# A change to a kernel

A Trainium2 kernel in raw Bass. Each change is traced through the code before it is run; then its result is given, and at the end why.

## The inputs

From the reference program:

~~~python
kernel_name = 'mk_perceiver_d2_seqx_r8_2aa58b'
~~~

The reference program's inputs, by name, type and shape:

~~~text
x: float32 [8, 32, 512]
ctx_4096: float32 [8, 512, 512]
mask_1x1xSxS2_ff0: float32 [1, 1, 32, 512]
L0_xattn_Wq: float32 [512, 4096]
L0_xattn_Wk: float32 [512, 1024]
L0_xattn_Wv: float32 [512, 1024]
L0_xattn_Wo: float32 [4096, 512]
L0_xattn_q_norm_w: float32 [128]
L0_xattn_k_norm_w: float32 [128]
L0_attn_up_w: float32 [128, 512]
L0_attn_gate_w: float32 [128, 512]
L0_attn_local_point: float32 [128]
L0_attn_local_approx_output: float32 [512, 128]
L0_attn_fuse_weight: float32 [512, 128, 6]
L0_attn_discount_factor: float32 [6]
L0_attn_ffn_gate_w: float32 [1248, 512]
L0_attn_ffn_up_w: float32 [1248, 512]
L0_attn_ffn_down_w: float32 [512, 1248]
L0_ffn_w1q: float32 [1376, 128]
L0_ffn_a1: float32 [2, 512]
L0_ffn_b1: float32 [1376, 2]
L0_ffn_w3q: float32 [1376, 128]
L0_ffn_a3: float32 [2, 512]
L0_ffn_b3: float32 [1376, 2]
L0_ffn_w2q: float32 [512, 344]
L0_ffn_a2: float32 [2, 1376]
L0_ffn_b2: float32 [512, 2]
L1_xattn_Wq: float32 [4096, 512]
L1_xattn_Wk: float32 [1024, 512]
L1_xattn_Wv: float32 [1024, 512]
L1_xattn_Wo: float32 [512, 4096]
L1_xattn_q_norm_w: float32 [128]
L1_xattn_k_norm_w: float32 [128]
L1_attn_Wq: float32 [512, 512]
L1_attn_Wk: float32 [128, 512]
L1_attn_Wv: float32 [128, 512]
L1_attn_Wo: float32 [512, 512]
L1_ffn_gate_w: float32 [16, 512]
L1_ffn_w_gate_up: float32 [16, 256, 512]
L1_ffn_w_down: float32 [16, 512, 128]
L1_ffn_shared_w_gate_up: float32 [1024, 512]
L1_ffn_shared_w_down: float32 [512, 512]
~~~

## The kernel

This version passes the check below. Parts that the changes do not touch are left out, as marked.

~~~python
from contextlib import ExitStack
import numpy as np
import concourse.bass as bass
from concourse import mybir
ALU = mybir.AluOpType
ACT = mybir.ActivationFunctionType
AX = mybir.AxisListType
F32 = mybir.dt.float32
F32R = mybir.dt.float32r
P = 128
B, SEQ, D = 8, 32, 512
TOK = B * SEQ
TT = TOK // P
BT = P // SEQ
DC = D // P
CTX = 512
CT = CTX // P
HEADS, KVH, HD = 32, 8, 128
GROUP = HEADS // KVH
UNIT_H = 4
# ... lines 21 to 25 left out
def need(eng, sem, value):
    if isinstance(value, int) and value <= 0:
        return
    eng.wait_ge(sem, value)
def mm3(nc, out, a, b, start, stop):
    nc.tensor.matmul(out, a[0], b[1], start=start, stop=False)
    nc.tensor.matmul(out, a[0], b[0], start=False, stop=False)
    return nc.tensor.matmul(out, a[1], b[0], start=False, stop=stop)
def as_f32(ap):
    return ap.bitcast(F32)
# ... lines 36 to 42 left out
class Space:
    def __init__(self, nc, ctx, tag):
        self.nc, self.ctx, self.tag = nc, ctx, tag
    def sb(self, name, shape, dt=F32):
        return self.ctx.enter_context(self.nc.sbuf_tensor(f"{self.tag}_{name}", shape, dt))
    def pair(self, name, shape):
        return self.sb(name + "_hi", shape, F32R), self.sb(name + "_lo", shape, F32R)
    def twins(self, name, shape):
        at = self.nc.sbuf_base
# ... lines 52 to 54 left out
    def ps(self, name, banks=1):
        return self.ctx.enter_context(self.nc.psum_tensor(f"{self.tag}_{name}", [P, 512 * banks], F32))
    def sem(self, name):
        sem = self.nc.alloc_semaphore(f"{self.tag}_{name}")
        SEMAPHORES.append(sem)
        return sem
class LayerNormT:
    def __init__(self, nc, s, x, ident, xT, banks, xn=None):
        self.nc, self.x, self.ident, self.xT, self.banks = nc, x, ident, xT, banks
# ... lines 64 to 75 left out
    def vector(self, dve, between=None):
        nc = self.nc
        for t in range(TT):
            nc.vector.bn_stats(self.stats[:, t, :], self.x[:, t, :]).then_inc(self.stats_done, 1)
        for t in range(TT):
            dve.wait_ge(self.stats_done, t + 1)
            nc.vector.bn_aggr(self.mv[:, t, :], self.stats[:, t, :]).then_inc(self.mv_done, 1)
        dve.wait_ge(self.rstd_done, 1)
        for t in range(TT):
            nc.vector.tensor_scalar(self.xn[:, t, :], self.x[:, t, :], self.mv[:, t, 0:1],
                                    self.rstd[:, t, 1:2], ALU.subtract, ALU.mult).then_inc(self.normed, 1)
        if between is not None:
            between()
        for t in range(TT):
            dve.wait_ge(self.hi_ready, t + 1)
            nc.vector.tensor_tensor(self.xT[1][:, :, t * P:(t + 1) * P],
                                    self.banks[t][:, :].rearrange("p (c k) -> p c k", c=DC),
                                    as_f32(self.xT[0][:, :, t * P:(t + 1) * P]),
                                    ALU.subtract).then_inc(self.lo_ready, 1)
# ... lines 95 to 123 left out
        self.loaded = [s.sem(f"{name}_loaded{i}") for i in range(2)]
# ... lines 125 to 129 left out
    def make_hi(self, act, pair, slot, used, per_tile, width=None):
# ... lines 131 to 135 left out
    def make_lo(self, dve, pair, slot, width=None):
# ... lines 137 to 143 left out
    def tile(self, slot):
        return self.split[0][:, slot, :], self.split[1][:, slot, :]
# ... lines 146 to 152 left out
def cross_attention(nc, tag, g, w, eps, latents_as_keys):
    latents = latents_as_keys
    with ExitStack() as outer:
        so = Space(nc, outer, tag)
        qT = so.sb("qT", [P, B, HEADS, SEQ])
# ... lines 158 to 171 left out
        self.nc, self.src = nc, src
        self.raw, lo = s.twins("cT_lo", [P, CT, DC * P])
        self.split = s.sb("cT_hi", [P, CT, DC * P], F32R), lo
        self.loaded = [s.sem(f"ctx_loaded{k}") for k in range(CT)]
# ... lines 176 to 195 left out
        self.nc, self.src, self.wkv, self.wkv_raw = nc, src, wkv, wkv_raw
        self.loaded = [s.sem(f"wo_loaded{i}") for i in range(self.RING)]
        self.hi_ready = s.sem("wo_hi")
        self.lo_ready = s.sem("wo_lo")
    def tile(self, n):
        return tuple(h[:, self.PLACES[n % self.RING], :] for h in self.wkv)
# ... lines 202 to 212 left out
def queries(nc, tag, g, w, eps, wkv, wkv_raw, qT, mask, klatT, context):
    x, ident = g["x"], g["ident"]
# ... lines 215 to 220 left out
    with ExitStack() as ctx:
        s = Space(nc, ctx, tag)
        xT = s.pair("xT", [P, DC, TOK])
# ... lines 224 to 226 left out
        ln = LayerNormT(nc, s, x, ident, xT, tbank, xn[:, 0:TT, :])
# ... lines 228 to 235 left out
        small_loaded = s.sem("small_loaded")
# ... lines 237 to 255 left out
        with nc.Block() as block:
# ... lines 257 to 292 left out
            def _(pe):
# ... lines 294 to 320 left out
                if vl is not None:
                    pe.wait_ge(wkv_lo, 8)
                    for j in range(NL):
                        half, t = divmod(j, TT)
# ... lines 325 to 327 left out
                    for j in range(2 * TT):
                        half, t = divmod(j, TT)
# ... lines 330 to 337 left out
            def _(act):
# ... lines 339 to 344 left out
                def place_latents(j):
                    half, t = divmod(j, TT)
# ... lines 347 to 383 left out
                if NL:
                    for j in range(2 * TT):
                        half, t = divmod(j, TT)
# ... lines 387 to 395 left out
            def _(dve):
# ... lines 397 to 402 left out
                def heads(ap):
# ... lines 404 to 440 left out
def attend(nc, tag, g, w, eps, wkv, qT, mask, klatT, vlat, context, wo):
    ident = g["ident"]
    tail = klatT is not None
    KEYS = CTX + (SEQ if tail else 0)
    with ExitStack() as ctx:
        s = Space(nc, ctx, tag)
        kT = (s.sb("kT_hi", [P, 2, UNIT_H, CTX], F32R),
# ... lines 448 to 457 left out
        sm = s.sb("sm", [P, 2, CTX]) if mask is not None else None
# ... lines 459 to 463 left out
        pT = s.sb("pT", [P, 2, CT + 1, P])
        on = s.sb("on", [P, 2, HD])
# ... lines 466 to 469 left out
        sbank = s.ps("sbank", 2)
        ptbank = s.ps("ptbank")
        obank = s.ps("obank")
# ... lines 473 to 490 left out
        s_done = s.sem("s_done")
# ... lines 492 to 496 left out
        o_done = s.sem("o_done")
        r_inv = s.sem("r_inv")
        o_normed = s.sem("o_normed")
# ... lines 500 to 511 left out
        def parts(b, hf):
# ... lines 513 to 515 left out
        with nc.Block() as block:
# ... lines 517 to 573 left out
            def _(pe):
# ... lines 575 to 650 left out
                def finish():
                    at = (B - 1) * SEQ
# ... lines 653 to 673 left out
            def _(act):
# ... lines 675 to 680 left out
                def exponential(a, k, bank):
                    act.wait_ge(m_done, a + 1)
                    need(act, pt_done, a - 1)
                    src = sm[:, k % 2, :] if mask is not None else bank[:, 0:KEYS]
# ... lines 685 to 710 left out
            def _(dve):
# ... lines 712 to 791 left out
                def finish():
# ... lines 793 to 799 left out
                    for pair in range(0, UNIT_H, 2):
                        for k in (pair, pair + 1):
                            pt_copy(LAST + k, k, ptbanks[k % 2], scores[k % 2])
                        for k in (pair, pair + 1):
                            dve.wait_ge(p_ready, LAST + k + 1)
                            inverse_sum(k)
                            if k + 2 < UNIT_H:
                                dve.wait_ge(s_done, LAST + k + 3)
# ... lines 808 to 813 left out
def project_out(nc, tag, g, w, oT, wo):
# ... lines 815 to 817 left out
    with ExitStack() as ctx:
        s = Space(nc, ctx, tag)
        o = s.pair("o", [P, 2, GROUP, TOK])
        ybank = [s.ps(f"ybank{t}") for t in range(TT)]
        o_hi = s.sem("o_hi")
        o_lo = s.sem("o_lo")
# ... lines 824 to 829 left out
        with nc.Block() as block:
# ... lines 831 to 836 left out
            def _(act):
                for n in range(NW):
                    need(act, used, n - 1)
                    nc.scalar.activation(split_of(o[0], n), heads_of(n), ACT.Copy).then_inc(o_hi, 1)
# ... lines 841 to 843 left out
            def _(dve):
                for n in range(NW):
                    dve.wait_ge(o_hi, n + 1)
                    nc.vector.tensor_tensor(split_of(o[1], n), heads_of(n), as_f32(split_of(o[0], n)),
                                            ALU.subtract).then_inc(o_lo, 1)
# ... lines 849 to 851 left out
                for t in range(TT):
                    nc.vector.tensor_tensor(x[:, t, :], x[:, t, :], ybank[t][:], ALU.add).then_inc(added, 1)
                dve.wait_ge(added, TT)
            @block.tensor
            def _(pe):
                for n in range(NW):
                    pe.wait_ge(o_lo, n + 1)
# ... lines 859 to 867 left out
class GatedTiles:
# ... lines 869 to 871 left out
    def __init__(self, nc, s, xT, tiles):
        self.nc, self.xT, self.tiles = nc, xT, tiles
# ... lines 874 to 881 left out
        self.ybank = [s.ps(f"ybank{i}") for i in range(TT)]
        self.loaded = [s.sem(f"loaded{i}") for i in range(self.RING)]
# ... lines 884 to 894 left out
    def load(self, sp, src, f, k):
        need(sp, self.dn_lo_sem, f - self.RING + 1)
        sp.dma_start(self.stage[:, k, :], src).then_inc(self.loaded[k], 16)
    def gu_hi(self, act, f, i, k):
        act.wait_ge(self.loaded[k], i * 16 + 16)
        need(act, self.gu_done_sem, f - 1)
        self.nc.scalar.activation(self.gu[0][:, k % 2, :], self.stage[:, k, :self.GU],
                                  ACT.Copy).then_inc(self.gu_hi_sem, 1)
    def gu_lo(self, dve, f, k):
        dve.wait_ge(self.gu_hi_sem, f + 1)
        self.nc.vector.tensor_tensor(self.gu[1][:, k % 2, :], self.stage[:, k, :self.GU],
                                     as_f32(self.gu[0][:, k % 2, :]), ALU.subtract).then_inc(self.gu_lo_sem, 1)
    def scalar(self, act, f, i, k, last):
# ... lines 908 to 914 left out
        nc.scalar.activation(self.dn[0][:, h, :], self.stage[:, k, self.GU:], ACT.Copy).then_inc(self.dn_hi_sem, 1)
        act.wait_ge(self.a_done_sem, f + 1)
        nc.scalar.activation(self.act[0][:, h, :], self.a[:, h, :], ACT.Copy).then_inc(self.act_hi_sem, 1)
    def vector(self, dve, f, k, last, combine=None):
        nc, h = self.nc, k % 2
        if not last:
            self.gu_lo(dve, f + 1, (k + 1) % self.RING)
        dve.wait_ge(self.silu_done_sem, f + 1)
        need(dve, self.act_hi_sem, f - 1)
        if combine is None:
            nc.vector.tensor_tensor(self.a[:, h, :], self.sg[:, h, :], self.gubank[h][:, TOK:2 * TOK],
                                    ALU.mult).then_inc(self.a_done_sem, 1)
        else:
            bank, sem, value, before = combine
            nc.vector.tensor_tensor(self.raw[:], self.sg[:, h, :], self.gubank[h][:, TOK:2 * TOK],
                                    ALU.mult).then_inc(self.a_raw_sem, 1)
            dve.wait_ge(sem, value)
            dve.wait_ge(self.a_raw_sem, before + 1)
            nc.vector.tensor_tensor(self.a[:, h, :], self.raw[:], bank, ALU.mult).then_inc(self.a_done_sem, 1)
        dve.wait_ge(self.dn_hi_sem, f + 1)
        nc.vector.tensor_tensor(self.dn[1][:, h, :], self.stage[:, k, self.GU:], as_f32(self.dn[0][:, h, :]),
                                ALU.subtract).then_inc(self.dn_lo_sem, 1)
        dve.wait_ge(self.act_hi_sem, f + 1)
        nc.vector.tensor_tensor(self.act[1][:, h, :], self.a[:, h, :], as_f32(self.act[0][:, h, :]),
                                ALU.subtract).then_inc(self.act_lo_sem, 1)
    def gate_up(self, pe, f, k):
# ... lines 941 to 943 left out
        for part in range(2):
            for c in range(DC):
                at = (part * DC + c) * P
# ... lines 947 to 958 left out
def split_tile(nc, act=None, dve=None, dst=None, src=None, hi_done=None, lo_done=None):
    if act is not None:
        nc.scalar.activation(dst[0], src, ACT.Copy).then_inc(hi_done, 1)
    else:
        nc.vector.tensor_tensor(dst[1], src, as_f32(dst[0]), ALU.subtract).then_inc(lo_done, 1)
def mixer(nc, tag, g, a):
    x, ident = g["x"], g["ident"]
    NF = a["mix_ffn"].shape[0]
    NT = TAYLOR + 1
    with ExitStack() as ctx:
        s = Space(nc, ctx, tag)
        xT = s.pair("xT", [P, DC, TOK])
        tbank = [s.ps(f"tbank{i}") for i in range(2)]
        ln = LayerNormT(nc, s, x, ident, xT, tbank)
# ... lines 973 to 1001 left out
        with nc.Block() as block:
# ... lines 1003 to 1035 left out
            def _(pe):
                ln.tensor(pe)
                ln.wait_ready(pe)
                pe.wait_ge(pw_lo, 1)
                for part in range(2):
                    for c in range(DC):
                        at = (part * DC + c) * P
# ... lines 1043 to 1059 left out
            def _(act):
                act.wait_ge(w_loaded, 48)
                split_tile(nc, act=act, dst=(pw[0][:], pw[1][:]), src=praw[:], hi_done=pw_hi)
                nc.scalar.activation(factor[:], disc[:], ACT.Exp, scale=-1.0).then_inc(factor_done, 1)
# ... lines 1064 to 1066 left out
                nc.scalar.activation(term[:, 0, :], mbank[:, TOK:2 * TOK], ACT.Copy).then_inc(m_read, 1)
# ... lines 1068 to 1076 left out
            def _(dve):
# ... lines 1078 to 1082 left out
                nc.vector.tensor_scalar(delta[:], mbank[:, 0:TOK], point[:, 0:1], None,
                                        ALU.subtract).then_inc(m_read, 1)
# ... lines 1085 to 1092 left out
                for t in range(TT):
                    dve.wait_ge(t_done, t + 1)
                    nc.vector.tensor_tensor(x[:, t, :], x[:, t, :], G.ybank[t][:], ALU.add).then_inc(added, 1)
# ... lines 1096 to 1100 left out
def lora_ffn(nc, tag, g, a):
    x, ident = g["x"], g["ident"]
    with ExitStack() as ctx:
        s = Space(nc, ctx, tag)
        xT = s.pair("xT", [P, DC, TOK])
        tbank = [s.ps(f"tbank{i}") for i in range(2)]
        ln = LayerNormT(nc, s, x, ident, xT, tbank)
# ... lines 1108 to 1126 left out
        ybank = [s.ps(f"ybank{i}") for i in range(TT)]
# ... lines 1128 to 1130 left out
        small_loaded = s.sem("small_loaded")
# ... lines 1132 to 1141 left out
        y_done, added = s.sem("y_done"), s.sem("added")
        with nc.Block() as block:
            @block.sync
            def _(sp):
                sp.dma_start(araw[:], a["lora_a"]).then_inc(a_loaded, 16)
                sp.dma_start(graw[:], a["lora_g"]).then_inc(g_loaded, 16)
                sp.dma_start(bw[:], a["lora_b"]).then_inc(small_loaded, 16)
                sp.dma_start(a2[:], a["lora_a2"]).then_inc(small_loaded, 16)
                sp.dma_start(b2[:], a["lora_b2"]).then_inc(small_loaded, 16)
# ... lines 1151 to 1155 left out
            def _(pe):
                ln.tensor(pe)
                for t in range(TT):
                    pe.wait_ge(xs_done, t + 1)
                    nc.tensor.transpose(lbank[:, t * P:(t + 1) * P], xs[:, t, :], ident[:]).then_inc(xs_tr, 1)
                ln.wait_ready(pe)
# ... lines 1162 to 1166 left out
                pe.wait_ge(small_loaded, 48)
# ... lines 1168 to 1188 left out
                for t in range(TT):
# ... lines 1190 to 1192 left out
                    nc.tensor.matmul(ybank[t][:], l2[:, t * P:(t + 1) * P], b2[:], start=False,
                                     stop=True).then_inc(y_done, 1)
# ... lines 1195 to 1198 left out
            def _(act):
                act.wait_ge(a_loaded, 16)
                nc.scalar.activation(aw[0][:], araw[:], ACT.Copy).then_inc(a_hi, 1)
                ln.scalar(act)
                act.wait_ge(xs_tr, TT)
                nc.scalar.activation(xsT[0][:], lbank[:, 0:TOK], ACT.Copy).then_inc(xs_hi, 1)
                act.wait_ge(g_loaded, 16)
                nc.scalar.activation(thirds(gw[0], 0), thirds(graw, 0), ACT.Copy).then_inc(g_hi, 1)
                act.wait_ge(la_done, 1)
                nc.scalar.activation(la[:], gubank[0][0:2 * LORA_R, 0:TOK], ACT.Copy, scale=0.5).then_inc(la_read, 1)
                for m in range(1, LORA_M):
                    nc.scalar.activation(thirds(gw[0], m), thirds(graw, m), ACT.Copy).then_inc(g_hi, 1)
                for f in range(LORA_F):
# ... lines 1212 to 1214 left out
                    if f == 2:
                        act.wait_ge(d_loaded, 16)
                        nc.scalar.activation(dw[0][:], draw[:], ACT.Copy).then_inc(d_hi, 1)
                act.wait_ge(hs_done, LORA_M)
                nc.scalar.activation(hs_s[0][:], hs[:], ACT.Copy).then_inc(hs_hi, 1)
                act.wait_ge(l2_done, 1)
                nc.scalar.activation(l2[:], lbank[0:LORA_R, 0:TOK], ACT.Copy, scale=0.5).then_inc(l2_read, 1)
            @block.vector
            def _(dve):
                ln.vector(dve)
                for t in range(TT):
                    dve.wait_ge(ln.normed, t + 1)
                    nc.vector.tensor_reduce(xs[:, t, :], ln.xn[:, t, :].rearrange("p (c k) -> p k c", c=DC),
                                            AX.X, ALU.add).then_inc(xs_done, 1)
                dve.wait_ge(a_hi, 1)
                nc.vector.tensor_tensor(aw[1][:], araw[:], as_f32(aw[0][:]), ALU.subtract).then_inc(a_lo, 1)
                dve.wait_ge(xs_hi, 1)
                nc.vector.tensor_tensor(xsT[1][:], lbank[:, 0:TOK], as_f32(xsT[0][:]), ALU.subtract).then_inc(xs_lo, 1)
                for m in range(LORA_M):
                    dve.wait_ge(g_hi, m + 1)
                    nc.vector.tensor_tensor(thirds(gw[1], m), thirds(graw, m), as_f32(thirds(gw[0], m)),
                                            ALU.subtract).then_inc(g_lo, 1)
                for f in range(LORA_F):
                    dve.wait_ge(silu_done, f + 1)
                    nc.vector.tensor_tensor(hid[:, f, :], sg[:, f % 2, :], gubank[f % 2][:, TOK:2 * TOK],
                                            ALU.mult).then_inc(hid_done, 1)
                    if f == 2:
                        dve.wait_ge(d_hi, 1)
                        nc.vector.tensor_tensor(dw[1][:], draw[:], as_f32(dw[0][:]), ALU.subtract).then_inc(d_lo, 1)
                    if f % LORA_REP == LORA_REP - 1:
                        m = f // LORA_REP
                        dve.wait_ge(hid_done, f + 1)
                        nc.vector.tensor_reduce(hs[:, m, :], hid[:, m * LORA_REP:(m + 1) * LORA_REP, :]
                                                .rearrange("p j k -> p k j"), AX.X, ALU.add).then_inc(hs_done, 1)
                dve.wait_ge(hs_hi, 1)
                nc.vector.tensor_tensor(hs_s[1][:], hs[:], as_f32(hs_s[0][:]), ALU.subtract).then_inc(hs_lo, 1)
                for t in range(TT):
# ... lines 1252 to 1304 stand in the diff
            def _(sp):
                sp.dma_start(wraw[:, 0, :], a["s_wq"]).then_inc(loaded[0], 16)
                sp.dma_start(wraw[:, 1, 0:DC * 2 * SKW], a["s_wkv"]).then_inc(loaded[1], 16)
# ... lines 1308 to 1392 stand in the diff
                def link(ins):
# ... lines 1394 to 1461 stand in the diff
    x, ident = g["x"], g["ident"]
    NF = SHARED_T + EXPERTS
    assert SHARED_T == GatedTiles.RING and NF % GatedTiles.RING == 0
    E = EXPERTS
    with ExitStack() as ctx:
        s = Space(nc, ctx, tag)
        xT = s.pair("xT", [P, DC, TOK])
        tbank = [s.ps(f"tbank{i}") for i in range(2)]
        rbank = s.ps("rbank")
        ln = LayerNormT(nc, s, x, ident, xT, tbank)
        G = GatedTiles(nc, s, xT, NF)
        cbank = tbank
        rraw = s.sb("rraw", [P, DC, E])
        rw = s.pair("rw", [P, DC, E])
        rank = s.sb("rank", [P, E])
        mine = s.sb("mine", [E, E])
        ones = s.sb("ones", [E, P])
        nmx = s.sb("nmx", [P, TT])
        pe_ = s.sb("prob", [P, TT, E])
        tot = s.sb("tot", [P, TT])
        inv = s.sb("inv", [P, TT])
        prob = s.sb("p", [P, TT, E])
        rest = s.sb("rest", [P, TT, E])
        hot = s.sb("hot", [P, 2, TT, E])
        tmp = s.sb("tmp", [P, TT, E])
        best = s.sb("best", [P, 2, TT])
        top = s.sb("top", [P, TT])
        comb = s.sb("comb", [P, TT, E])
        combT = s.sb("combT", [E, TOK])
        diag = s.sb("diag", [E, E, TOK])
        r_loaded = s.sem("r_loaded")
# ... lines 1493 to 1500 left out
        with nc.Block() as block:
            @block.sync
            def _(sp):
                sp.dma_start(rraw[:], a["e_router"]).then_inc(r_loaded, 16)
                sp.dma_start(rank[:], a["e_rank"]).then_inc(r_loaded, 16)
                sp.dma_start(mine[:], a["ident"][0:E, 0:E]).then_inc(r_loaded, 16)
# ... lines 1507 to 1516 left out
            def _(pe):
                ln.tensor(pe)
                ln.wait_ready(pe)
# ... lines 1520 to 1547 left out
            def _(act):
                act.wait_ge(r_loaded, 48)
                nc.scalar.activation(rw[0][:], rraw[:], ACT.Copy).then_inc(r_hi, 1)
# ... lines 1551 to 1563 left out
            def _(dve):
                links = [0]
                def link(ins):
                    ins.then_inc(chain, 1)
                    links[0] += 1
                    dve.wait_ge(chain, links[0])
                def wide(ap):
                    return ap.unsqueeze(2).broadcast_to([P, TT, E])
# ... lines 1572 to 1574 left out
                nc.vector.tensor_tensor(rw[1][:], rraw[:], as_f32(rw[0][:]), ALU.subtract).then_inc(r_lo, 1)
# ... lines 1576 to 1598 left out
                nc.vector.tensor_tensor(comb[:], tmp[:], wide(top[:, :]), ALU.mult).then_inc(comb_done, 1)
                def step(i):
                    for k in range(G.RING):
# ... lines 1602 to 1605 left out
                        if is_at(f, G.RING - 1):
# ... lines 1607 to 1609 left out
                            nc.vector.tensor_tensor(diag[:], combT[:, :].unsqueeze(1).broadcast_to([E, E, TOK]),
                                                    mine[:, :].unsqueeze(2).broadcast_to([E, E, TOK]),
                                                    ALU.mult).then_inc(diag_done, 1)
                peeled(dve, NF // G.RING, step)
                dve.wait_ge(G.down_done_sem, NF)
                for t in range(TT):
                    nc.vector.tensor_tensor(x[:, t, :], x[:, t, :], G.ybank[t][:], ALU.add).then_inc(added, 1)
def build_program(nc, phases=99, **a):
    with ExitStack() as ctx:
        s = Space(nc, ctx, "g")
        x = s.sb("x", [P, TT, D])
        ident = s.sb("ident", [P, P])
        stage, stage_r = s.twins("stage", [P, 2, DC * UW])
        g = {"x": x, "ident": ident, "stage": stage, "stage_r": stage_r, "vlat_dram": a["vlat_dram"], "a": a}
        loaded = s.sem("loaded")
        stored = s.sem("stored")
        SEMAPHORES.clear()
        with nc.Block() as block:
            @block.sync
            def _(sp):
                sp.dma_start(x[:], a["x"].rearrange("(t p) d -> p t d", p=P)).then_inc(loaded, 16)
                sp.dma_start(ident[:], a["ident"]).then_inc(loaded, 16)
                sp.wait_ge(loaded, 32)
# ... lines 1633 to 1656 left out
def lay_out(i):
    def c_major(w_cn):
        n = w_cn.shape[1]
        return w_cn.reshape(DC, P, n).transpose(1, 0, 2).reshape(P, DC * n)
    def halves(w_cn, width):
# ... lines 1662 to 1664 left out
    def heads(wo):
# ... lines 1666 to 1674 left out
    o["l1_wq"] = halves(i["L1_xattn_Wq"].T, UW)
    o["l1_wo"] = heads(i["L1_xattn_Wo"].T)
    o["l1_norm"] = np.stack([i["L1_xattn_q_norm_w"], i["L1_xattn_k_norm_w"]], 1)
    return lay_out_rest(i, o)
def lay_out_rest(i, o):
    def tile_gud(gate, up, down):
        n = gate.shape[0]
        out = np.zeros((P, GatedTiles.WIDTH), np.float32)
        for part, w in enumerate((gate, up)):
            view = out[:, part * DC * P:(part + 1) * DC * P].reshape(P, DC, P)
            view[:, :, :n] = w.T.reshape(DC, P, n).transpose(1, 0, 2)
        out[:n, GatedTiles.GU:] = down.T
        return out
    def c_major(w_cn):
        n = w_cn.shape[1]
        return w_cn.reshape(DC, P, n).transpose(1, 0, 2).reshape(P, DC * n)
    gw, uw, dw = i["L0_attn_ffn_gate_w"], i["L0_attn_ffn_up_w"], i["L0_attn_ffn_down_w"]
    F = gw.shape[0]
    o["mix_ffn"] = np.stack([tile_gud(gw[k:k + P], uw[k:k + P], dw[:, k:k + P]) for k in range(0, F, P)])
    o["mix_proj"] = np.concatenate([c_major(i["L0_attn_gate_w"].T), c_major(i["L0_attn_up_w"].T)], 1)
    o["mix_point"] = i["L0_attn_local_point"].reshape(P, 1)
    o["mix_disc"] = i["L0_attn_discount_factor"]
    o["mix_out"] = np.concatenate([i["L0_attn_local_approx_output"].T[:, None, :],
                                   i["L0_attn_fuse_weight"].transpose(1, 2, 0)], 1)
    padded = LORA_M * P
    def by_tile(w):
        lead = w.shape[:-1]
        out = np.zeros(lead + (LORA_REP, padded), np.float32)
        out[..., :LORA_HQ] = w.reshape(lead + (LORA_REP, LORA_HQ))
        out = out.reshape(lead + (LORA_REP, LORA_M, P))
        return np.swapaxes(out, -3, -2).reshape(lead + (LORA_F * P,))
    o["lora_g"] = np.stack([by_tile(i["L0_ffn_w1q"].T), by_tile(i["L0_ffn_w3q"].T)], 1)
    d = np.zeros((padded, D), np.float32)
    d[:LORA_HQ] = i["L0_ffn_w2q"].T
    o["lora_d"] = d.reshape(LORA_M, P, D).transpose(1, 0, 2)
    la = np.zeros((D, P), np.float32)
    la[:, 0:LORA_R] = i["L0_ffn_a1"].T
    la[:, LORA_R:2 * LORA_R] = i["L0_ffn_a3"].T
    o["lora_a"] = la.reshape(DC, P, P).transpose(1, 0, 2)
    lb = np.zeros((2 * LORA_R, 2, LORA_F * P), np.float32)
    lb[0:LORA_R, 0] = by_tile(i["L0_ffn_b1"].T)
    lb[LORA_R:, 1] = by_tile(i["L0_ffn_b3"].T)
# ... lines 1717 to 1726 stand in the diff
    for e in range(EXPERTS):
        eg, eu = np.split(i["L1_ffn_w_gate_up"][e], 2)
        tiles.append(tile_gud(eg, eu, i["L1_ffn_w_down"][e]))
    o["e_w"] = np.stack(tiles)
    o["e_router"] = i["L1_ffn_gate_w"].T.reshape(DC, P, EXPERTS).transpose(1, 0, 2)
    o["e_rank"] = np.tile(np.arange(EXPERTS, 0, -1, dtype=np.float32), (P, 1))
    return o
def tables():
    theta, factor, hi_f, lo_f, orig = 500000.0, 32.0, 4.0, 1.0, 1024
    f32 = np.float32
    inv = (f32(1.0) / f32(theta) ** (np.arange(0, SD, 2, dtype=f32) / f32(SD))).astype(f32)
    wavelen = (f32(2.0 * np.pi) / inv).astype(f32)
    base = np.where(wavelen > orig / lo_f, inv / f32(factor), inv).astype(f32)
    smooth = ((orig / wavelen - lo_f) / (hi_f - lo_f)).astype(f32)
    smoothed = ((1.0 - smooth) * base / f32(factor) + smooth * base).astype(f32)
    medium = ~(wavelen < orig / lo_f) & ~(wavelen > orig / hi_f)
    freqs = np.arange(SEQ, dtype=f32)[:, None] * np.where(medium, smoothed, base).astype(f32)[None, :]
    freqs = freqs.astype(f32)
# ... lines 1745 to 1753 stand in the diff
    given = {name: np.asarray(v) for name, v in inputs.items()}
    nc = bacc.Bacc("TRN2", target_bir_lowering=False, num_devices=1)
    arrays, aps = {}, {}
    for name, v in lay_out(given).items():
        v = np.ascontiguousarray(v)
        arrays[f"in_{name}"] = v
        aps[name] = nc.dram_tensor(f"in_{name}", v.shape, mybir.dt.from_np(v.dtype), kind="ExternalInput").ap()
    aps["vlat_dram"] = nc.dram_tensor("vlat_dram", (TOK, 2 * UW), F32).ap()
    aps["out"] = nc.dram_tensor("out_dram", (TOK, D), F32, kind="ExternalOutput").ap()
    build_program(nc, **aps)
    r = run_bass_kernel_spmd(nc, [arrays], core_ids=[0])
    return r.results[0]["out_dram"].reshape(B, SEQ, D)
~~~

## The check

Each version is built for the chip and then run in the instruction-level simulator with its race detector on. The run must end, and the outputs must be finite and agree with the reference within bounds. A version can fail by a data race, a semaphore race, a deadlock, NaN or inf, wrong values, a read of memory that it has not written, or a refusal by the build. The simulator fills memory that was never written with NaN and refuses most reads of bytes that still belong to an earlier tile. The race detector takes semaphore waits and drains, with what follows from them, as order. Queue order serves between TensorE's matmuls and transposes, except in the row-tile case below; on another engine it does not order a compute instruction's write after an earlier compute instruction's read, whatever the distance. It also counts as data races, when nothing orders them, two engines on one PSUM bank and 32-partition quadrant, reads included; two matmuls from different row tiles of one tiling mode into one bank and quadrant; and two Pool instructions in which different Q7 cores both read or both write the same 16 partitions, the cores being counted from each operand's start partition. A wait on an engine's compute instruction covers its earlier compute instructions. Most reads of SBUF or PSUM bytes last written under another tensor's name are refused, padding included.

## Change 1, to the kernel above

~~~diff
--- before.py
+++ after.py
@@ -1252,53 +1252,59 @@
                     dve.wait_ge(y_done, t + 1)
                     nc.vector.tensor_tensor(x[:, t, :], x[:, t, :], ybank[t][:], ALU.add).then_inc(added, 1)
 SH, SKV = 32, 8
+SREP = SH // SKV
 SD = D // SH
-SROWS = P // SD
 SKW = SKV * SD
+SHALF = P // SEQ
 def self_attention(nc, tag, g, a):
     x, ident = g["x"], g["ident"]
-    NJ = D // P
+    NG = BT * SKV
     with ExitStack() as ctx:
         s = Space(nc, ctx, tag)
         xT = s.pair("xT", [P, DC, TOK])
-        bank = [s.ps(f"bank{i}") for i in range(4)]
+        bank = [s.ps(f"bank{t}", 2) for t in range(TT)]
         sbank = s.ps("sbank", 2)
         obank = s.ps("obank")
         ybank = s.ps("ybank")
-        ln = LayerNormT(nc, s, x, ident, xT, bank[0:2])
+        KV = D
+        ln = LayerNormT(nc, s, x, ident, xT, [b[:, 0:D] for b in bank])
         NWR = 3
         wraw = s.sb("wraw", [P, NWR, DC * D])
         ws = s.pair("ws", [P, NWR, DC * D])
         rope = s.sb("rope", [P, 2, SD])
-        blocks = s.sb("blocks", [P, SROWS])
+        blocks = s.sb("blocks", [P, SKV])
+        vblocks = s.sb("vblocks", [P, 2, SKV])
+        spread = s.sb("spread", [P, BT, P])
         causal = s.sb("causal", [P, SEQ])
         rot = s.sb("rot", [P, TT, SH + SKV, SD])
         q = s.sb("q", [P, TT, SH, SD])
         k = s.sb("k", [P, TT, SKV, SD])
-        ko = s.sb("ko", [P, TT, NJ, SROWS, SD])
         v = s.sb("v", [P, TT, SKW])
-        qT = s.sb("qT", [P, TT, NJ, P])
-        kT = s.sb("kT", [P, NJ, SROWS, P])
-        sc = s.sb("sc", [P, SH, SEQ])
-        mx = s.sb("mx", [P, SH])
-        sm = s.sb("sm", [P, TT, SH])
-        pr = s.sb("pr", [P, SH, SEQ])
-        prT = s.sb("prT", [P, SH, BT, SEQ])
-        on = s.sb("on", [P, D])
-        oT = s.pair("oT", [P, DC, P])
+        qT = s.sb("qT", [P, TT, BT, SREP, SEQ])
+        kT = s.sb("kT", [P, TT, BT, SKV, SEQ])
+        vb = s.sb("vb", [P, TT, 2, BT, SKW])
+        sc = s.sb("sc", [P, TT, NG, SEQ])
+        mx = s.sb("mx", [P, TT, NG])
+        sm = s.sb("sm", [P, TT, NG])
+        inv = s.sb("inv", [P, TT, NG])
+        pr = s.sb("pr", [P, TT, NG, SEQ])
+        pn = s.sb("pn", [P, TT, NG, SEQ])
+        pT = s.sb("pT", [P, TT, BT * 2, P])
+        oT = s.pair("oT", [P, TT, DC, P])
         loaded = [s.sem(f"loaded{i}") for i in range(NWR)]
         small_loaded = s.sem("small_loaded")
         w_hi, w_lo = s.sem("w_hi"), s.sem("w_lo")
         proj, roped = s.sem("proj"), s.sem("roped")
         v_read = s.sem("v_read")
         chain = s.sem("chain")
-        q_tr, q_read = s.sem("q_tr"), s.sem("q_read")
-        k_tr, k_read = s.sem("k_tr"), s.sem("k_read")
+        qk_tr, q_read, k_read = s.sem("qk_tr"), s.sem("q_read"), s.sem("k_read")
         s_done = s.sem("s_done")
+        s_read = s.sem("s_read")
         e_in, e_done = s.sem("e_in"), s.sem("e_done")
-        zeroed, p_tr = s.sem("zeroed"), s.sem("p_tr")
-        o_done, o_normed = s.sem("o_done"), s.sem("o_normed")
-        o_tr, o_hi, o_lo = s.sem("o_tr"), s.sem("o_hi"), s.sem("o_lo")
+        v_spread, vb_ready = s.sem("v_spread"), s.sem("vb_ready")
+        p_normed, p_tr = s.sem("p_normed"), s.sem("p_tr")
+        pt_first, pt_second = s.sem("pt_first"), s.sem("pt_second")
+        o_done, o_hi, o_lo = s.sem("o_done"), s.sem("o_hi"), s.sem("o_lo")
         y_done, added = s.sem("y_done"), s.sem("added")
         with nc.Block() as block:
             @block.sync
@@ -1308,85 +1314,104 @@
                 sp.dma_start(rope[:], a["s_rope"]).then_inc(small_loaded, 16)
                 sp.dma_start(blocks[:], a["s_blocks"]).then_inc(small_loaded, 16)
                 sp.dma_start(causal[:], a["s_causal"]).then_inc(small_loaded, 16)
+                sp.dma_start(vblocks[:], a["s_vblocks"]).then_inc(small_loaded, 16)
+                sp.dma_start(spread[:], a["s_spread"]).then_inc(small_loaded, 16)
                 sp.dma_start(wraw[:, 2, :], a["s_wo"]).then_inc(loaded[2], 16)
             @block.gpsimd
             def _(pool):
-                nc.gpsimd.memset(prT[:], 0.0).then_inc(zeroed, 1)
                 ln.gpsimd(pool)
             WIDTHS = [DC * D, DC * 2 * SKW, DC * D]
             @block.scalar
             def _(act):
+                def w_part(i):
+                    act.wait_ge(loaded[i], 16)
+                    nc.scalar.activation(ws[0][:, i, :WIDTHS[i]], wraw[:, i, :WIDTHS[i]],
+                                         ACT.Copy).then_inc(w_hi, 1)
+                w_part(0)
                 ln.scalar(act)
-                for i, n in enumerate(WIDTHS):
-                    act.wait_ge(loaded[i], 16)
-                    nc.scalar.activation(ws[0][:, i, :n], wraw[:, i, :n], ACT.Copy).then_inc(w_hi, 1)
+                w_part(1)
                 for t in range(TT):
-                    act.wait_ge(roped, t + 1)
-                    nc.scalar.activation(v[:, t, :], bank[2 * t + 1][:, SKW:2 * SKW], ACT.Copy).then_inc(v_read, 1)
+                    act.wait_ge(proj, t + 1)
+                    nc.scalar.activation(v[:, t, :], bank[t][:, KV + SKW:KV + 2 * SKW], ACT.Copy).then_inc(v_read, 1)
+                w_part(2)
                 for t in range(TT):
-                    act.wait_ge(q_tr, t + 1)
-                    nc.scalar.activation(qT[:, t, :, :], bank[2 * t][:, :].rearrange("p (j n) -> p j n", j=NJ),
+                    act.wait_ge(qk_tr, t + 1)
+                    nc.scalar.activation(qT[:, t, :, :, :],
+                                         bank[t][:, 0:D].rearrange("p (r b n) -> p b r n", r=SREP, b=BT),
                                          ACT.Copy).then_inc(q_read, 1)
                 for t in range(TT):
                     act.wait_ge(e_in, t + 1)
-                    need(act, p_tr, t)
-                    nc.scalar.activation(pr[:], sc[:], ACT.Exp).then_inc(e_done, 1)
-                    act.wait_ge(o_tr, t + 1)
-                    need(act, y_done, t)
-                    nc.scalar.activation(oT[0][:], obank[:, :].rearrange("p (c n) -> p c n", c=DC),
+                    nc.scalar.activation(pr[:, t, :, :], sc[:, t, :, :], ACT.Exp).then_inc(e_done, 1)
+                for t in range(TT):
+                    act.wait_ge(p_tr, t + 1)
+                    nc.scalar.activation(pT[:, t, 0:BT, :], bank[t][:, 0:D].rearrange("p (i n) -> p i n", i=BT),
+                                         ACT.Copy).then_inc(pt_first, 1)
+                    act.wait_ge(o_done, t + 1)
+                    nc.scalar.activation(oT[0][:, t, :, :].rearrange("p r (b n) -> p r b n", b=BT),
+                                         obank[:, :].rearrange("p (b r n) -> p r b n", b=BT, r=SREP),
                                          ACT.Copy).then_inc(o_hi, 1)
             @block.tensor
             def _(pe):
                 ln.tensor(pe)
                 ln.wait_ready(pe)
                 for t in range(TT):
-                    for i, n in enumerate((D, 2 * SKW)):
+                    for i, n, at in ((0, D, 0), (1, 2 * SKW, KV)):
                         pe.wait_ge(w_lo, i + 1)
                         for c in range(DC):
-                            last = mm3(nc, bank[2 * t + i][:, 0:n], tuple(h[:, c, t * P:(t + 1) * P] for h in xT),
+                            last = mm3(nc, bank[t][:, at:at + n], tuple(h[:, c, t * P:(t + 1) * P] for h in xT),
                                        tuple(w[:, i, c * n:(c + 1) * n] for w in ws), c == 0, c == DC - 1)
                     last.then_inc(proj, 1)
                 for t in range(TT):
                     pe.wait_ge(roped, t + 1)
                     pe.wait_ge(v_read, t + 1)
-                    for j in range(NJ):
-                        last = nc.tensor.transpose(bank[2 * t][:, j * P:(j + 1) * P],
-                                                   q[:, t, j * SROWS:(j + 1) * SROWS, :]
-                                                   .rearrange("p h d -> p (h d)"), ident[:])
-                    last.then_inc(q_tr, 1)
-                    for j in range(NJ):
-                        last = nc.tensor.transpose(bank[2 * t + 1][:, j * P:(j + 1) * P],
-                                                   ko[:, t, j, :, :].rearrange("p h d -> p (h d)"), ident[:])
-                    last.then_inc(k_tr, 1)
+                    nc.tensor.transpose(bank[t][:, KV:KV + P], k[:, t, :, :].rearrange("p h d -> p (h d)"), ident[:])
+                    for r in range(SREP):
+                        last = nc.tensor.transpose(bank[t][:, r * P:(r + 1) * P],
+                                                   q[:, t, r * SKV:(r + 1) * SKV, :].rearrange("p h d -> p (h d)"),
+                                                   ident[:])
+                    last.then_inc(qk_tr, 1)
+                pe.wait_ge(small_loaded, 80)
                 for t in range(TT):
                     pe.wait_ge(q_read, t + 1)
                     pe.wait_ge(k_read, t + 1)
-                    need(pe, e_in, t)
-                    for j in range(NJ):
-                        for b in range(BT):
-                            last = nc.tensor.matmul(
-                                sbank[b * SEQ:(b + 1) * SEQ, j * SROWS * SEQ:(j + 1) * SROWS * SEQ],
-                                qT[:, t, j, b * SEQ:(b + 1) * SEQ], kT[:, j, :, b * SEQ:(b + 1) * SEQ],
-                                start=True, stop=True)
+                    need(pe, s_read, t)
+                    for b in range(BT):
+                        last = nc.tensor.matmul(sbank[:, b * SKV * SEQ:(b + 1) * SKV * SEQ],
+                                                qT[:, t, b, :, :].rearrange("p r n -> p (r n)"),
+                                                kT[:, t, b, :, :].rearrange("p h n -> p (h n)"), start=True, stop=True)
                     last.then_inc(s_done, 1)
-                    pe.wait_ge(p_tr, t + 1)
-                    for h in range(SH):
-                        kv = h // (SH // SKV)
-                        last = nc.tensor.matmul(obank[:, h * SD:(h + 1) * SD],
-                                                prT[:, h, :, :].rearrange("p b q -> p (b q)"),
-                                                v[:, t, kv * SD:(kv + 1) * SD], start=True, stop=True)
+                    for b in range(BT):
+                        last = nc.tensor.matmul(bank[t][:, b * SKW:(b + 1) * SKW], spread[:, b, :], v[:, t, :],
+                                                start=True, stop=True)
+                    last.then_inc(v_spread, 1)
+                def values(t):
+                    pe.wait_ge(p_normed, t + 1)
+                    pe.wait_ge(vb_ready, t + 1)
+                    for i in range(2 * BT):
+                        last = nc.tensor.transpose(bank[t][:, i * P:(i + 1) * P],
+                                                   pn[:, t, i * SHALF:(i + 1) * SHALF, :]
+                                                   .rearrange("p h n -> p (h n)"), ident[:])
+                    last.then_inc(p_tr, 1)
+                    pe.wait_ge(pt_first, t + 1)
+                    pe.wait_ge(pt_second, t + 1)
+                    need(pe, o_lo, t)
+                    for b in range(BT):
+                        for half in range(2):
+                            last = nc.tensor.matmul(obank[:, b * P:(b + 1) * P], vb[:, t, half, b, :],
+                                                    pT[:, t, 2 * b + half, :], start=(half == 0), stop=(half == 1))
                     last.then_inc(o_done, 1)
-                    pe.wait_ge(o_normed, t + 1)
-                    for c in range(DC):
-                        last = nc.tensor.transpose(obank[:, c * P:(c + 1) * P], on[:, c * P:(c + 1) * P], ident[:])
-                    last.then_inc(o_tr, 1)
+                def out(t):
                     pe.wait_ge(o_lo, t + 1)
                     pe.wait_ge(w_lo, NWR)
                     need(pe, added, t)
                     for c in range(DC):
-                        last = mm3(nc, ybank[:], tuple(h[:, c, :] for h in oT),
+                        last = mm3(nc, ybank[:], tuple(h[:, t, c, :] for h in oT),
                                    tuple(w[:, 2, c * D:(c + 1) * D] for w in ws), c == 0, c == DC - 1)
                     last.then_inc(y_done, 1)
+                values(0)
+                out(0)
+                values(1)
+                out(1)
             @block.vector
             def _(dve):
                 links = [0]
@@ -1394,68 +1419,98 @@
                     ins.then_inc(chain, 1)
                     links[0] += 1
                     dve.wait_ge(chain, links[0])
-                ln.vector(dve)
-                for i, n in enumerate(WIDTHS):
+                def w_part(i):
                     dve.wait_ge(w_hi, i + 1)
-                    nc.vector.tensor_tensor(ws[1][:, i, :n], wraw[:, i, :n], as_f32(ws[0][:, i, :n]),
-                                            ALU.subtract).then_inc(w_lo, 1)
-                dve.wait_ge(small_loaded, 48)
-                H2 = SD // 2
-                for t in range(TT):
+                    nc.vector.tensor_tensor(ws[1][:, i, :WIDTHS[i]], wraw[:, i, :WIDTHS[i]],
+                                            as_f32(ws[0][:, i, :WIDTHS[i]]), ALU.subtract).then_inc(w_lo, 1)
+                def rotate(t):
+                    H2 = SD // 2
                     dve.wait_ge(proj, t + 1)
-                    for src, dst, heads, at in ((bank[2 * t][:, 0:D], q, SH, 0),
-                                                (bank[2 * t + 1][:, 0:SKW], k, SKV, SH)):
+                    parts = []
+                    for src, dst, heads, at in ((bank[t][:, 0:D], q, SH, 0), (bank[t][:, KV:KV + SKW], k, SKV, SH)):
                         halves = src.rearrange("p (h d) -> p h d", d=SD)
+                        if heads == SKV:
+                            dve.wait_ge(v_read, t + 1)
                         def table(i, lo, hi):
                             return rope[:, i, lo:hi].unsqueeze(1).broadcast_to([P, heads, hi - lo])
                         nc.vector.tensor_tensor(rot[:, t, at:at + heads, 0:H2], halves[:, :, H2:SD],
                                                 table(1, 0, H2), ALU.mult)
                         nc.vector.tensor_tensor(rot[:, t, at:at + heads, H2:SD], halves[:, :, 0:H2],
                                                 table(1, H2, SD), ALU.mult)
-                        link(nc.vector.tensor_tensor(dst[:, t, :, :], halves, table(0, 0, SD), ALU.mult))
-                        link(nc.vector.tensor_tensor(dst[:, t, :, :], dst[:, t, :, :],
-                                                     rot[:, t, at:at + heads, :], ALU.add))
-                    rep = SH // SKV
-                    nc.vector.tensor_copy(
-                        ko[:, t, :, :, :].rearrange("p j (g r) d -> p (j g) r d", r=rep),
-                        k[:, t, :, :].unsqueeze(2).broadcast_to([P, SKV, rep, SD])).then_inc(roped, 1)
-                for t in range(TT):
-                    dve.wait_ge(k_tr, t + 1)
-                    need(dve, s_done, t)
-                    for j in range(NJ):
+                        parts.append((nc.vector.tensor_tensor(dst[:, t, :, :], halves, table(0, 0, SD), ALU.mult),
+                                      dst, heads, at))
+                    link(parts[-1][0])
+                    for _, dst, heads, at in parts:
+                        last = nc.vector.tensor_tensor(dst[:, t, :, :], dst[:, t, :, :],
+                                                       rot[:, t, at:at + heads, :], ALU.add)
+                    last.then_inc(roped, 1)
+                def key_blocks(t):
+                    dve.wait_ge(qk_tr, t + 1)
+                    nc.vector.tensor_tensor(
+                        kT[:, t, :, :, :],
+                        bank[t][:, KV:KV + P].rearrange("p (b n) -> p b n", b=BT).unsqueeze(2)
+                        .broadcast_to([P, BT, SKV, SEQ]),
+                        blocks[:, :].unsqueeze(1).unsqueeze(3).broadcast_to([P, BT, SKV, SEQ]),
+                        ALU.mult).then_inc(k_read, 1)
+                def wide(ap):
+                    return ap.unsqueeze(2).broadcast_to([P, NG, SEQ])
+                def shifted(t):
+                    dve.wait_ge(s_done, t + 1)
+                    last = nc.vector.scalar_tensor_tensor(
+                        out=sc[:, t, :, :], in0=sbank[:, :].rearrange("p (h n) -> p h n", h=NG), scalar=SD ** -0.5,
+                        in1=causal[:, :].unsqueeze(1).broadcast_to([P, NG, SEQ]), op0=ALU.mult, op1=ALU.add)
+                    last.then_inc(s_read, 1)
+                    dve.wait_ge(s_read, t + 1)
+                    link(nc.vector.tensor_reduce(mx[:, t, :], sc[:, t, :, :], AX.X, ALU.max))
+                    nc.vector.tensor_tensor(sc[:, t, :, :], sc[:, t, :, :], wide(mx[:, t, :]),
+                                            ALU.subtract).then_inc(e_in, 1)
+                def value_blocks(t):
+                    dve.wait_ge(v_spread, t + 1)
+                    for half in range(2):
                         last = nc.vector.tensor_tensor(
-                            kT[:, j, :, :],
-                            bank[2 * t + 1][:, j * P:(j + 1) * P].unsqueeze(1).broadcast_to([P, SROWS, P]),
-                            blocks[:, :].unsqueeze(2).broadcast_to([P, SROWS, P]), ALU.mult)
-                    last.then_inc(k_read, 1)
-                    dve.wait_ge(s_done, t + 1)
-                    need(dve, e_done, t)
-                    link(nc.vector.scalar_tensor_tensor(
-                        out=sc[:], in0=sbank[:, :].rearrange("p (h n) -> p h n", h=SH), scalar=SD ** -0.5,
-                        in1=causal[:, :].unsqueeze(1).broadcast_to([P, SH, SEQ]), op0=ALU.mult, op1=ALU.add))
-                    link(nc.vector.tensor_reduce(mx[:], sc[:], AX.X, ALU.max))
-                    nc.vector.tensor_tensor(sc[:], sc[:], mx[:, :].unsqueeze(2).broadcast_to([P, SH, SEQ]),
-                                            ALU.subtract).then_inc(e_in, 1)
+                            vb[:, t, half, :, :].rearrange("p b (h d) -> p b h d", d=SD),
+                            bank[t][:, 0:BT * SKW].rearrange("p (b h d) -> p b h d", b=BT, d=SD),
+                            vblocks[:, half, :].unsqueeze(1).unsqueeze(3).broadcast_to([P, BT, SKV, SD]), ALU.mult)
+                    last.then_inc(vb_ready, 1)
+                def normalised(t):
                     dve.wait_ge(e_done, t + 1)
-                    link(nc.vector.tensor_reduce(sm[:, t, :], pr[:], AX.X, ALU.add))
-                    link(nc.vector.reciprocal(sm[:, t, :], sm[:, t, :]))
-                    dve.wait_ge(zeroed, 1)
-                    need(dve, o_done, t)
-                    for b in range(BT):
-                        rows = slice(b * SEQ, (b + 1) * SEQ)
-                        last = nc.vector.transpose(prT[rows, :, b, :], pr[rows, :, :])
-                    last.then_inc(p_tr, 1)
-                    dve.wait_ge(o_done, t + 1)
-                    need(dve, o_tr, t)
-                    nc.vector.tensor_tensor(on[:, :].rearrange("p (h d) -> p h d", h=SH),
-                                            obank[:, :].rearrange("p (h d) -> p h d", h=SH),
-                                            sm[:, t, :].unsqueeze(2).broadcast_to([P, SH, SD]),
-                                            ALU.mult).then_inc(o_normed, 1)
+                    link(nc.vector.tensor_reduce(sm[:, t, :], pr[:, t, :, :], AX.X, ALU.add))
+                    link(nc.vector.reciprocal(inv[:, t, :], sm[:, t, :]))
+                    nc.vector.tensor_tensor(pn[:, t, :, :], pr[:, t, :, :], wide(inv[:, t, :]),
+                                            ALU.mult).then_inc(p_normed, 1)
+                def second_pt(t):
+                    dve.wait_ge(p_tr, t + 1)
+                    nc.vector.tensor_copy(pT[:, t, BT:2 * BT, :],
+                                          bank[t][:, D:2 * D].rearrange("p (i n) -> p i n", i=BT)).then_inc(pt_second, 1)
+                def o_rest(t):
                     dve.wait_ge(o_hi, t + 1)
-                    nc.vector.tensor_tensor(oT[1][:], obank[:, :].rearrange("p (c n) -> p c n", c=DC),
-                                            as_f32(oT[0][:]), ALU.subtract).then_inc(o_lo, 1)
+                    nc.vector.tensor_tensor(oT[1][:, t, :, :].rearrange("p r (b n) -> p r b n", b=BT),
+                                            obank[:, :].rearrange("p (b r n) -> p r b n", b=BT, r=SREP),
+                                            as_f32(oT[0][:, t, :, :]).rearrange("p r (b n) -> p r b n", b=BT),
+                                            ALU.subtract).then_inc(o_lo, 1)
+                def add(t):
                     dve.wait_ge(y_done, t + 1)
                     nc.vector.tensor_tensor(x[:, t, :], x[:, t, :], ybank[:], ALU.add).then_inc(added, 1)
+                ln.vector(dve, lambda: w_part(0))
+                w_part(1)
+                dve.wait_ge(small_loaded, 80)
+                rotate(0)
+                rotate(1)
+                key_blocks(0)
+                key_blocks(1)
+                shifted(0)
+                value_blocks(0)
+                normalised(0)
+                shifted(1)
+                second_pt(0)
+                value_blocks(1)
+                w_part(2)
+                normalised(1)
+                o_rest(0)
+                second_pt(1)
+                add(0)
+                o_rest(1)
+                add(1)
 EXPERTS = 16
 SHARED_T = 4
 def experts(nc, tag, g, a):
@@ -1717,10 +1772,12 @@
     o["lora_b"] = lb
     o["lora_a2"] = by_tile(i["L0_ffn_a2"]).reshape(LORA_R, LORA_F, P).transpose(2, 1, 0)
     o["lora_b2"] = i["L0_ffn_b2"].T
-    o["s_wq"] = c_major(i["L1_attn_Wq"].T)
+    def by_repeat(w):
+        return w.reshape(SKV, SREP, SD, -1).transpose(1, 0, 2, 3).reshape(D, -1)
+    o["s_wq"] = c_major(by_repeat(i["L1_attn_Wq"]).T)
     o["s_wkv"] = c_major(np.concatenate([i["L1_attn_Wk"].T, i["L1_attn_Wv"].T], 1))
-    o["s_wo"] = c_major(i["L1_attn_Wo"].T)
-    o["s_rope"], o["s_blocks"], o["s_causal"] = tables()
+    o["s_wo"] = c_major(by_repeat(i["L1_attn_Wo"].T))
+    o["s_rope"], o["s_blocks"], o["s_vblocks"], o["s_spread"], o["s_causal"] = tables()
     sg, su = np.split(i["L1_ffn_shared_w_gate_up"], 2)
     sd = i["L1_ffn_shared_w_down"]
     tiles = [tile_gud(sg[k:k + P], su[k:k + P], sd[:, k:k + P]) for k in range(0, SHARED_T * P, P)]
@@ -1745,9 +1802,13 @@
     cos, sin = np.cos(freqs), np.sin(freqs)
     rope = np.stack([np.concatenate([cos, cos], 1), np.concatenate([-sin, sin], 1)], 1)
     rope = np.tile(rope, (BT, 1, 1)).astype(f32)
-    blocks = (np.arange(P)[:, None] // SD == np.arange(SROWS)[None, :]).astype(f32)
+    rows = np.arange(P)
+    blocks = (rows[:, None] // SD == np.arange(SKV)[None, :]).astype(f32)
+    vblocks = (rows[:, None, None] // SEQ + SHALF * np.arange(2)[None, :, None]
+               == np.arange(SKV)[None, None, :]).astype(f32)
+    spread = (rows[:, None, None] == SEQ * np.arange(BT)[None, :, None] + rows[None, None, :] % SEQ).astype(f32)
     causal = np.where(np.arange(SEQ)[None, :] <= np.arange(SEQ)[:, None], 0.0, -3.0e38)
-    return rope, blocks, np.tile(causal, (BT, 1)).astype(f32)
+    return rope, blocks, vblocks, spread, np.tile(causal, (BT, 1)).astype(f32)
 def kernel(**inputs):
     import concourse.bacc as bacc
     from concourse.bass_utils import run_bass_kernel_spmd
~~~

### Trace

1. Diff in order.
- Constants: SREP=4 and SHALF=4 are added, SROWS goes, NG=BT*SKV=32.
- PSUM: `bank` becomes two 2-bank tensors, and LayerNorm gets `b[:, 0:D]` of each.
- SBUF: `vblocks`, `spread`, `vb`, `inv`, `pn` and `pT` are new. `ko`, `prT` and `on` go. `qT`, `kT`, `sc`, `mx`, `pr` and `oT` change shape.
- Semaphores: `qk_tr`, `s_read`, `v_spread`, `vb_ready`, `p_normed`, `pt_first` and `pt_second` are new.
- sync: two more loads on `small_loaded`. Pool: the memset goes.
- scalar, tensor, vector: reordered per t, with `values`/`out` on PE and a hand-written schedule on DVE.
- Host: `by_repeat` on Wq and Wo, and new tables.

2. Space. PSUM is 2*2 + 2 + 1 + 1 = 8 banks, which fits exactly. SBUF bytes per partition: xT 8192, wraw 24576, ws 49152, small tables 2400, rot 5120, q 4096, k 1024, v 1024, qT 4096, kT 8192, vb 8192, sc 8192, mx/sm/inv 768, pr+pn 16384, pT 8192, oT 8192. The sum is 157792. With x, ident, the global stage (UW unseen; 16 KiB if 512) and about 4 KiB of xn it is near 183000, against roughly 212992 usable. The margin is wide.

3. LayerNorm on the new banks. `self.banks[t][:, :].rearrange("p (c k) -> p c k", c=DC)` takes a 512-column view. bank[0] and bank[1] start in different PSUM banks (0 and 2), so the two tiles stay apart. `ln.wait_ready(pe)` has an unseen body, but it guards the same first projection write as before.

4. Does hoisting `w_part(0)` block? ACT runs it before `ln.scalar`, waiting only on loaded[0]=16, a pure DMA. DVE runs it as `between`, after issuing `normed`, waiting w_hi 1. ACT has already passed that point, so no cycle forms. w_hi and w_lo still count 1, 2, 3 in index order.

5. Projection. For t, i=0 writes columns 0:512 (first bank) and i=1 writes 512:768 (second bank). `last.then_inc(proj, 1)` follows both. ACT reads v at 640:768 after proj t+1. DVE reads q from the first bank at once, but `if heads == SKV: dve.wait_ge(v_read, t + 1)` stands before it reads k from the second bank. ACT and DVE therefore never share that bank.

6. `rotate` has fewer links. The four rot writes and two products precede `link(parts[-1][0])`; a wait on the last product covers the earlier ones. The two adds then read rot and dst safely. `roped` on the k add covers the q add. The loop-local `heads` is used by `table` immediately, so the closure holds the right value.

7. Transposes for t. PE waits roped and v_read at t+1, closing the WAR on both banks of bank[t]. k goes to 512:640 and q to r*128. ACT reads the first bank into qT; DVE `key_blocks` reads the second. Views: bank column r*128+b*32+n goes to qT[b,r,n]. The kT operands have three free dims: in0 steps 32,0,1 and in1 steps 0,1,0. Three 3-D patterns are what the Trainium skill's scalar-operand notes give for the tensor_tensor layout, partitions being separate. Legal.

8. Small tables. rope, blocks, causal, vblocks and spread are five loads, 5*16=80. Both `wait_ge(small_loaded, 80)` ask for the full total, so no partial count can satisfy them. PE waits before `spread`; DVE waits before rope and the rest.

9. Scores. sbank columns b*256:(b+1)*256: b=0,1 fill one bank, b=2,3 the next, and none straddles. t=1 waits s_read 1, incremented by the only sbank reader. Row (r,n) and column (b,g,key) give head (g,r), since `blocks` keeps rows g*16..g*16+15. causal depends on row%32 = n, still right. -3e38 minus a max stays finite.

10. `shifted` ordering. DVE waits s_read t+1 before the reduce and links the reduce before the in-place subtract, so both RAW and WAR are covered. sc and pr are indexed by t, so the removed `need(dve, e_done, t)` and `need(act, p_tr, t)` have nothing left to protect.

11. Value spread. It writes bank[t] 0:512 after q_read t+1, the last reader there. spread gives out[m] = v[32b + m%32]. Each matmul has start=True on its own columns. The Trainium skill's PSUM page says first_mm clears bits, not data, so earlier columns survive. `value_blocks` reads this bank after v_spread, when ACT has finished there. vb[(hh,n),half,b,h,d] survives where hh+4*half==h.

12. `values(t)`. Eight transposes write both banks of bank[t]. The first bank's reader is closed by vb_ready t+1, the second bank's by k_read t+1, waited earlier on PE. pn slice i=2b+half holds groups b*8+4*half onward, matching pT[2b+half] and vb[half,b]. ACT copies i=0..3 (first bank), DVE i=4..7 (second): no shared bank. Does the accumulation interleave? Per b, half 0 starts and half 1 stops before the next b starts, so no open group loses its bits.

13. obank reuse. t=1 waits o_lo 1; `o_rest` itself waits o_hi, so both readers are done and they are also serial with each other. obank column (b,r,n) goes to oT[r,(b n)], rows (g,d). Feature order r*128+g*16+d equals `by_repeat`'s (SREP,SKV,SD) on Wo.T rows, and Wq's outputs use it too. oT is per t; ybank t=1 waits added 1.

14. Deadlock walk.
- DVE reaches shifted(0) once PE scores 0 is done. PE scores 1 needs s_read 1 only.
- normalised(0) needs e_done 1, which ACT reaches after w_part(2) and both q_reads.
- shifted(1) precedes second_pt(0), and ACT needs e_in 2 before serving p_tr 1, so that is satisfied.
- PE values(0) gets pt_second 1. DVE then does value_blocks(1), w_part(2), normalised(1) and o_rest(0) on o_hi 1.
- out(0) has o_lo 1 and w_lo 3. values(1) gives p_tr 2, and DVE second_pt(1) follows.
- add(0) uses y_done 1, o_rest(1) uses o_hi 2, out(1) uses added 1, add(1) ends. No cycle.

15. Unwritten reads and names. vb, pT, pn and kT are written over all partitions and indices before use. The removed `zeroed` wait guarded only prT, now gone. The host tables have shapes [P,2,8] and [P,4,128], matching their tiles. No SROWS use remains in the printed lines.

16. Weighing. No step left a fault. The riskiest access is PE's overwrite of both halves of bank[t] in `values`, closed by `pe.wait_ge(vb_ready, t + 1)` together with the earlier k_read wait. Next is the shared second bank in `rotate`, closed by its v_read wait. The forecast is that the version passes, with residual risk in unseen LayerNorm lines and access-pattern limits.

Verdict before the run: it passes the check (chance of passing: 88 in 100).

### Result

The version passed the check.

## Why change 1 passed

A near version failed with a data race:

~~~text
PsumBankConflict: PSUM bank conflict (core 0): Activation READ(s1_bank0) and the earlier DVE READ(s1_bank0) both use PSUM bank 1, partitions 0-31, and nothing orders them: the earlier instruction is DVE instruction #1540 and engine Activation is only synchronized with DVE instructions through #1534.
Prior Instruction I-9207 : DVE TensorTensor out=[dt.float32@s1_k_set:[[256, 128], [1, 128]]] in=[dt.float32@s1_bank0_set+512:[[1024, 128], [1, 128]], dt.float32@s1_rope_set:[[32, 128], [0, 8], [1, 16]]] op=AluOpType.mult  update:S[s1_chain]++1
[cut]
~~~

From that version to this one:

~~~diff
--- before.py
+++ after.py
@@ -1430,4 +1430,6 @@
                     for src, dst, heads, at in ((bank[t][:, 0:D], q, SH, 0), (bank[t][:, KV:KV + SKW], k, SKV, SH)):
                         halves = src.rearrange("p (h d) -> p h d", d=SD)
+                        if heads == SKV:
+                            dve.wait_ge(v_read, t + 1)
                         def table(i, lo, hi):
                             return rope[:, i, lo:hi].unsqueeze(1).broadcast_to([P, heads, hi - lo])
~~~

The easiest place to break was the second PSUM bank of `bank[t]`, which holds both k (columns 512 to 639) and v (640 to 767).

Before the change, ACT copied v only after `act.wait_ge(roped, t + 1)`, so DVE had finished reading k. The change makes ACT wait only for `act.wait_ge(proj, t + 1)`, the same signal that starts DVE's `rotate`. Both engines could then read that bank together. Disjoint columns do not help. The check counts reads by two engines in one bank and 32-partition quadrant, and the Trainium skill's PSUM page says such a pair collides on trn2, reads included.

The line that keeps order is `dve.wait_ge(v_read, t + 1)` under `if heads == SKV:`. DVE works on q in the first bank, then touches k only after ACT's v copy has completed.

The near version differs only by lacking that condition and wait. Its message names an Activation read of `s1_bank0` against a DVE TensorTensor that reads `s1_bank0_set+512` with the rope table and writes `s1_k_set`: the k product, in PSUM bank 1. Activation was synchronized with DVE only through #1534, and the product was #1540. The Activation operand is cut, so the v copy is the likely partner.

The trace in hindsight. The forecast was right. Step 5 decided it: it found the wait on `v_read` before DVE's k reads in the bank that ACT reads for v. Step 16 ranks this place second, behind PE's overwrite in `values`, though the near version failed exactly here.

One statement in step 14 is too narrow: PE's scores for t=1 wait not only for `s_read` 1 but also for `q_read` 2 and `k_read` 2. ACT makes both q reads before its first `e_in` wait, and DVE calls `key_blocks(1)` before `shifted(0)`, so the conclusion of no cycle stands. The recount gives 8 PSUM banks, 157792 bytes for the listed SBUF tensors, and 5*16=80 for `small_loaded`.

Step 2 assumed UW as 512, and step 3 rested on the left-out body of `ln.wait_ready`. The pass settles, for the simulator, the doubts left in step 16 about LayerNorm lines and access-pattern limits. It was not run on a chip.

To carry over. When a change replaces one engine's late wait on a PSUM bank with an earlier one, list every other engine that reads that bank and find the wait that separates them, even for reads of disjoint columns.
